# A change to a kernel

A Trainium2 kernel in raw Bass. Each change is traced through the code before it is run; then its result is given, and at the end why.

## The inputs

The reference program's inputs, by name, type and shape:

~~~text
L0_attn_x: float32 [4, 1024, 128]
L0_attn_in_proj_w: float32 [128, 512]
L0_attn_in_proj_b: float32 [512]
L0_attn_conv_w: float32 [256, 1, 4]
L0_attn_conv_b: float32 [256]
L0_attn_x_proj_w: float32 [256, 288]
L0_attn_x_proj_b: float32 [288]
L0_attn_dt_proj_w: float32 [16, 256]
L0_attn_dt_proj_b: float32 [256]
L0_attn_D: float32 [256]
L0_attn_out_proj_w: float32 [256, 128]
L0_attn_out_proj_b: float32 [128]
L0_ffn_Wg: float32 [128, 8]
L0_ffn_bg: float32 [8]
L0_ffn_Wt: float32 [128, 1]
L0_ffn_bt: float32 [1]
L0_ffn_W1: float32 [8, 128, 512]
L0_ffn_b1: float32 [8, 512]
L0_ffn_W2: float32 [8, 512, 128]
L0_ffn_b2: float32 [8, 128]
L0_c: float32 [4, 128]
L0_wmod: float32 [128, 768]
L1_attn_qkv_w: float32 [384, 128]
L1_attn_out_w: float32 [128, 128]
L1_ffn_wqkv: float32 [2, 128, 1536]
L1_ffn_q_scale: float32 [2, 64]
L1_ffn_k_scale: float32 [2, 64]
L1_ffn_wo: float32 [2, 512, 128]
L1_ffn_ln_g: float32 [2, 128]
L1_ffn_ln_b: float32 [2, 128]
L1_ffn_w1: float32 [2, 128, 682]
L1_ffn_b1: float32 [2, 682]
L1_ffn_w2: float32 [2, 341, 128]
L1_ffn_b2: float32 [2, 128]
L1_c: float32 [4, 128]
L1_wmod: float32 [128, 768]
~~~

## The kernel

This version passes the check below. Parts that the changes do not touch are left out, as marked.

~~~python
from contextlib import ExitStack
import numpy as np
import concourse.bass as bass
from concourse import mybir
ALU = mybir.AluOpType
ACT = mybir.ActivationFunctionType
F32 = mybir.dt.float32
F16 = mybir.dt.float16
F32R = mybir.dt.float32r
AX_X = mybir.AxisListType.X
P = 128
NB = 4
L = 1024
T = NB * L
TILE = 512
PAIRS = T // (2 * TILE)
XCW = L + 4
# ... lines 18 to 20 left out
class PhaseMemory:
# ... lines 22 to 30 left out
    def sb(self, name, shape, dt=F32):
        return self.stack.enter_context(self.nc.sbuf_tensor(self.prefix + name, shape, dt))
    def ps(self, name, shape, dt=F32):
        return self.stack.enter_context(self.nc.psum_tensor(self.prefix + name, shape, dt))
    def sem(self, name):
        self.sems.append(self.nc.alloc_semaphore(name=self.prefix + name))
# ... lines 37 to 42 stand in the diff
    return engine.tensor_tensor(lo.bitcast(F32R), full, hi, ALU.subtract)
def product(nc, out, w, x, start, stop):
# ... lines 45 to 78 stand in the diff
        raw = m.sb("raw", [P, 6, NB])
        sign = m.sb("sign", [P, 2, NB])
# ... lines 81 to 86 left out
        with nc.Block() as block:
            @block.scalar
            def _(act):
                act.wait_ge(loaded, n_loads)
                nc.scalar.activation(silu_c[:, :], cT[:, :], ACT.Silu).then_inc(silu_done, 1)
            @block.tensor
            def _(pe):
                pe.wait_ge(silu_done, 1)
                for j in range(6):
                    last = nc.tensor.matmul(acc[:, j, :], wmod[:, j * P:(j + 1) * P], silu_c[:, :], start=True, stop=True)
                last.then_inc(mm_done, 1)
            @block.vector
            def _(dve):
# ... lines 100 to 103 left out
                nc.vector.tensor_scalar(mod[:, 1::3, :], raw[:, 1::3, :], 1.0, None, ALU.add).then_inc(step, 1)
                nc.vector.tensor_scalar(sign[:, :, :], raw[:, 2::3, :], 0.0, 2.0, ALU.is_ge, ALU.mult).then_inc(step, 1)
                nc.vector.scalar_tensor_tensor(out=size[:, :, :], in0=raw[:, 2::3, :], scalar=-1.0, in1=raw[:, 2::3, :],
                                               op0=ALU.mult, op1=ALU.max).then_inc(step, 1)
                dve.wait_ge(step, 5)
                nc.vector.tensor_scalar(size2[:, :, :], size[:, :, :], 0.25, None, ALU.max).then_inc(step, 1)
# ... lines 110 to 116 stand in the diff
        lnv = m.sb("lnv", [P, 2, TILE])
        rstd = m.sb("rstd", [P, 2, TILE])
        xn = m.sb("xn", [P, 2, TILE])
# ... lines 120 to 123 left out
        var_done = m.sem("var_done")
        ln_done = m.sem("ln_done")
# ... lines 126 to 131 stand in the diff
            @block.tensor
            def _(pe):
                def centre(t):
                    if t >= 4:
                        pe.wait_ge(xn_done, t - 3)
                    nc.tensor.matmul(cen[:, t % 4, :], center, x[:, tile(t)], start=True, stop=True).then_inc(cen_done, 1)
# ... lines 138 to 147 left out
            def _(act):
# ... lines 149 to 156 left out
                for t in range(NT):
# ... lines 158 to 166 left out
                    nc.scalar.activation(rstd[:, t % 2, :], lnv[:, t % 2, :], ACT.Exp, scale=-0.5).then_inc(rstd_done, 1)
            @block.vector
            def _(dve):
                for t in range(NT):
                    b = t * TILE // L
                    dve.wait_ge(rstd_done, t + 1)
                    if t >= 2:
# ... lines 174 to 185 stand in the diff
        xc = m.sb("xc", [P, 2, 2 * XCW])
# ... lines 187 to 210 left out
        with nc.Block() as block:
            @block.tensor
            def _(pe):
# ... lines 214 to 218 left out
                def x_proj(t, j):
                    for k in range(3):
                        out = p_xp[0:32, 0, :] if k == 0 else p_xp[:, k, :]
                        lo, hi = (0, 32) if k == 0 else (32 + (k - 1) * P, 32 + k * P)
# ... lines 223 to 331 left out
            def _(pool):
                for t in range(NT):
                    pool.wait_ge(soft_done, 2 * t + 2)
                    nc.gpsimd.tensor_tensor(delta[:, :, cols(t)], delta[:, :, cols(t)], soft[:, :, :], ALU.add).then_inc(sum_out, 1)
                    pool.wait_ge(sum_out, t + 1)
                    pool.wait_ge(xp_out, 3 * t + 6)
                    nc.gpsimd.tensor_tensor(w[:, :, cols(t)], u[:, :, cols(t)], delta[:, :, cols(t)], ALU.mult).then_inc(w_out, 1)
            @block.sync
            def _(sp):
                for j in range(2):
                    nc.sync.sem_inc(B_out[j], 16)
                for p in range(PAIRS):
                    for j in range(2):
                        sp.wait_ge(xp_out, 3 * (2 * p + j) + 4)
                        sp.dma_start(B_dram[:, cols(2 * p + j)], dsB[16:32, j, :]).then_inc(B_out[j], 16)
                for j in range(2):
                    sp.wait_ge(B_out[j], 16 * (PAIRS + 1))
def mamba_scan(nc, tag, W, x, u, delta, w, zs, B_dram, ident, mod):
    NG = 4
    CH = NS // NG
    ND = 2
    NI = 3
    NT = 2
    U = 2 * NS
# ... lines 356 to 373 left out
        y_done = m.sem("y_done")
# ... lines 375 to 390 left out
            def _(sp):
                sp.dma_start(out_w[:, :, :], W["out_w"]).then_inc(out_w_in, 16)
                for b in range(NB):
                    for q in range(CH):
                        n = CH * b + q
                        if n >= 2:
                            sp.wait_ge(inp_done, 8 * (n - 1))
                        sp.dma_start(Bb[:, q % 2, :, :], B_dram[q * NG:(q + 1) * NG, b * L:(b + 1) * L].partition_broadcast(P)
                                     ).then_inc(B_in[q % 2], 16)
            @block.scalar
            def _(act):
                nc.scalar.preload_act_table_set(LN_EXP)
                for b in range(NB):
                    for k, (q, c, n, i) in enumerate(units):
                        wait_ring(act, place(b, k))
                        nc.scalar.activation(ring[place(b, k) % ND][:, :], delta[:, c, b * L:(b + 1) * L], ACT.Exp,
                                             scale=-float(n + 1)).then_inc(dec_done, 1)
                        if k == 23:
                            act.wait_ge(init_done, 3)
                            nc.scalar.activation(x[:, b * L:(b + 1) * L], x[:, b * L:(b + 1) * L], ACT.Identity,
                                                 bias=gate_b[:, b:b + 1]).then_inc(xb_done, 1)
            @block.gpsimd
            def _(pool):
                for b in range(NB):
                    for k, (q, c, n, i) in enumerate(units):
                        at = U * b + k
                        pool.wait_ge(B_in[q % 2], 32 * b + 16 * (q // 2) + 16)
                        if at >= NI:
                            pool.wait_ge(st_done, at - NI + 1)
                        nc.gpsimd.tensor_tensor(inp[:, at % NI, :], w[:, c, b * L:(b + 1) * L], Bb[:, q % 2, i, :], ALU.mult).then_inc(inp_done, 1)
# ... lines 421 to 482 left out
def moe_gate(nc, tag, h, gate_w, gate_b, ident, w_dram, to_split, weights_loaded, n_loads):
    E, NT = 8, T // P
# ... lines 485 to 493 left out
        gate = m.sb("gate", [P, NT, E])
# ... lines 495 to 506 left out
        hi_done = m.sem("hi_done")
        lo_done = m.sem("lo_done")
        with nc.Block() as block:
            @block.scalar
            def _(act):
                with nc.scalar.Fori(0, PAIRS) as p:
                    for j in range(2):
                        act.wait_ge(lg_mm, 2 * p + j + 1)
                        nc.scalar.activation(hs[:, j, :], h[:, cols(2 * p + j)], ACT.Copy).then_inc(hs_done, 1)
                act.wait_ge(step, 2)
                nc.scalar.activation(ex[:, :, :], gate[:, :, :], ACT.Exp).then_inc(exp_done, 1)
                nc.scalar.activation(ez[:, :], lg[:, :, E], ACT.Exp, scale=-1.0).then_inc(exp_done, 1)
# ... lines 519 to 580 left out
            def _(pool):
                for n, (full, hi, lo) in enumerate(to_split):
                    pool.wait_ge(hi_done, n + 1)
                    lower(nc.gpsimd, lo, full, hi).then_inc(lo_done, 1)
            @block.sync
            def _(sp):
                sp.wait_ge(wT_done, 3)
                sp.dma_start(w_dram.rearrange("p (e t) k -> (e t) p k", e=E), wT[:, :, :]).then_inc(stored, 16)
                sp.wait_ge(stored, 16)
def moe(nc, tag, x, h, w1, b1, w2, b2, w_dram, mod):
    E, K = 8, 4
    NT = T // TILE
    U = NT * E
# ... lines 594 to 610 left out
        hi_done = m.sem("hi_done")
        hi_act_done = m.sem("hi_act_done")
        lo_done = m.sem("lo_done")
        h_hi_done = m.sem("h_hi_done")
        h_done = m.sem("h_done")
# ... lines 616 to 620 left out
        x_done = m.sem("x_done")
        A = len(ON_ACT)
        def tile(t):
            return slice(t * TILE, (t + 1) * TILE)
        with nc.Block() as block:
            @block.sync
            def _(sp):
                for t in range(NT):
                    p, j = divmod(t, 2)
                    if t >= 2:
                        sp.wait_ge(mul_done, E * (t - 1))
                        sp.wait_ge(b_done, t - 1)
                    src = w_dram[p:p + 1, :, :].rearrange("p (e t) k -> (p e) (t k)", e=E)[:, j * TILE:(j + 1) * TILE]
                    sp.dma_start(wb[:, j, :, :], src.partition_broadcast(P)).then_inc(w_in[j], 16)
                    sp.dma_start(wT[:, j, :], src).then_inc(w_in[j], 16)
# ... lines 636 to 739 left out
QT = P
# ... lines 741 to 748 left out
MASKED = -1e30
# ... lines 750 to 759 left out
def rope_qkv(nc, tag, h, qkv_w, rope, qs, k_first, v, vgc, blk, parts, filled, loads, clears):
    NT = T // TILE
# ... lines 762 to 765 left out
        hi = m.sb("hi", [P, 2, 2, TILE])
        lo = m.sb("lo", [P, 2, 2, TILE])
# ... lines 768 to 777 left out
        hi_done = m.sem("hi_done")
        lo_done = m.sem("lo_done")
# ... lines 780 to 782 left out
        written = [m.sem(f"written{j}") for j in range(2)]
        def tile(t):
            return slice(t * TILE, (t + 1) * TILE)
# ... lines 786 to 877 left out
def band_attention(nc, tag, qs, k_first, v, vgc, blk, head_mask, cm, ident, qx, kst, parts, q_in, k_in, oT):
    W2 = 2 * QT
    RT, RP = 3, 6
# ... lines 881 to 1186 left out
def out_project(nc, tag, x, oT, w, mod_gate):
    with PhaseMemory(nc, tag) as m:
        p_o = m.ps("p_o", [P, 2, 512])
        mm_done = m.sem("mm_done")
        x_done = m.sem("x_done")
        with nc.Block() as block:
            @block.tensor
            def _(pe):
                with nc.tensor.Fori(0, PAIRS) as p:
                    for j in range(2):
                        pe.wait_ge(x_done, 2 * p + j + 1)
                        nc.tensor.matmul(p_o[:, j, :], w, oT[:, cols(2 * p + j)],
                                         start=True, stop=True).then_inc(mm_done, 1)
            @block.vector
            def _(dve):
                nc.vector.sem_inc(x_done, 2)
                with nc.vector.Fori(0, PAIRS) as p:
                    for j in range(2):
                        dve.wait_ge(mm_done, 2 * p + j + 1)
                        xt = x[:, cols(2 * p + j)]
                        nc.vector.scalar_tensor_tensor(out=xt, in0=p_o[:, j, :], scalar=mod_gate(p), in1=xt, op0=ALU.mult,
                                                       op1=ALU.add).then_inc(x_done, 1)
HF = 8
DF = 64
WIN = 64
VF = HF * DF
HID = 341
HR = HID - 2 * P
HIDP = 352
LN_SCALE = 65536.0
# ... lines 1217 to 1239 stand in the diff
    NH2 = 2 * NI
    RP = 3
    blocks, zsel, sel8 = dc[:, 0:P], dc[:, P:P + 32], dc[:, P + 32:P + 40]
    with PhaseMemory(nc, tag) as m:
        q = m.sb("q", [P, 4, L])
        k = m.sb("k", [P, 4, WIN + L])
        v = m.sb("v", [P, NI, VF])
        v_mid = m.sb("v_mid", [P, NI, VF])
        oT = m.sb("oT", [P, 4, L])
        sh_hi = m.sb("sh_hi", [P, 2, TILE])
        sh_lo = m.sb("sh_lo", [P, 2, TILE])
# ... lines 1251 to 1265 left out
        bank = [m.ps(f"bank{n}", [P, 512]) for n in range(8)]
        init = m.sem("init")
        parts_hi = m.sem("parts_hi")
        parts_done = m.sem("parts_done")
# ... lines 1270 to 1296 left out
        y_done = m.sem("y_done")
# ... lines 1298 to 1301 left out
            return H // 2 % NI, H % 2
# ... lines 1303 to 1308 stand in the diff
                        sp.wait_ge(v_done, NI * b + 4 * j + 4)
                        if b > 0:
                            sp.wait_ge(av_done, NH2 * (b - 1) + 2 * min(4 * j + 5, NI))
                        if b == 0 and j == 0:
                            sp.wait_ge(init, 2)
                        sp.dma_start(v_mid[WIN:P, t0:t0 + 4, :], v[0:WIN, t0:t0 + 4, :]).then_inc(mid_in[j], 16)
                        sp.dma_start(v_mid[0:WIN, t0 + 1:t1 + 1, :], v[WIN:P, t0:t1, :]).then_inc(mid_in[j], 16)
            @block.tensor
            def _(pe):
                def project(u):
# ... lines 1319 to 1327 left out
                    for a in range(2):
                        last = product(nc, bank[2 * a + n % 2][:, :], [w[:, 2 * z + a, r * P:(r + 1) * P] for w in W["qk"]],
# ... lines 1330 to 1340 left out
                def squares_q(b, j):
# ... lines 1342 to 1346 left out
                    for r in range(4):
                        last = nc.tensor.matmul(bank[6][32 * r:32 * r + 32, :], zsel, sqq[:, r, :], start=True, stop=True)
# ... lines 1349 to 1365 left out
                def scores(H):
# ... lines 1367 to 1376 left out
                    for rr in range(2):
                        r = 2 * hf + rr
                        for z in range(2):
                            rows = slice(z * WIN, (z + 1) * WIN)
                            for e in range(2):
                                c0 = i * QT + e * WIN
                                last = nc.tensor.matmul(bank[2 * hf + z][e * WIN:(e + 1) * WIN, rr * KW:(rr + 1) * KW],
                                                        q[rows, r, c0:c0 + WIN], k[rows, r, c0:c0 + KW], start=True, stop=True)
                    last.then_inc(s_done, 1)
                def turn(H):
# ... lines 1387 to 1392 left out
                    for p in range(2):
                        pe.wait_ge(pn_done, 2 * H + p + 1)
                        for c in (2 * p, 2 * p + 1):
                            last = turn_block(bank[4 + hf], c, pr[:, H % RP, c, :])
# ... lines 1397 to 1399 left out
                def values(H):
# ... lines 1401 to 1410 left out
                    for rr in range(2):
                        r = 2 * hf + rr
                        for e in range(2):
                            for z in range(2):
                                hd, c0 = 2 * r + z, (2 * rr + z) * QT + e * WIN
                                last = nc.tensor.matmul(
                                    bank[6 + g % 2][z * WIN:(z + 1) * WIN, r * QT + e * WIN:r * QT + (e + 1) * WIN],
                                    (v if e else v_mid)[:, i, hd * DF:(hd + 1) * DF], prT[:, hf, c0:c0 + WIN],
                                    start=True, stop=True)
                    last.then_inc(av_done, 1)
                def output(b, j):
                    pe.wait_ge(oc_done, NI * b + 4 * j + 4)
                    pe.wait_ge(max_done, 4 * NH2 * (b + 1))
                    for r in range(4):
# ... lines 1425 to 1430 stand in the diff
                            value_product(b, t)
# ... lines 1432 to 1560 left out
            def _(dve):
                def split(b, j, part):
                    if part == 0:
# ... lines 1564 to 1573 stand in the diff
                    dve.wait_ge(pq_done, u + 1)
                    if u >= 2:
# ... lines 1576 to 1578 left out
                    for a in (1, 0):
                        if a == 0:
                            dve.wait_ge(sq_done, u + 1)
                        last = nc.vector.scalar_tensor_tensor(
                            out=turned[:, u % 2, a, :], in0=bank[2 * a + u % 2][:, :],
                            scalar=W["scales"][:, 2 * z + a:2 * z + a + 1],
                            in1=tables[:, 2 * z + a, j * TILE:(j + 1) * TILE], op0=ALU.mult, op1=ALU.mult)
                    last.then_inc(turned_done, 1)
                def scale(ku):
# ... lines 1588 to 1626 left out
                def evacuate(H):
# ... lines 1628 to 1631 left out
                    else:
                        dve.wait_ge(qt_mm, 2 * (H // NH2) + 2)
# ... lines 1634 to 1646 stand in the diff
                    for n in range(NU):
                        if n + 1 < NU:
# ... lines 1649 to 1651 left out
                        if n % 2 == 1 and n > 1:
                            scale((u0 + n) // 2 - 1)
                    scale((u0 + NU) // 2 - 1)
# ... lines 1655 to 1675 left out
            def _(pool):
                def add(u):
# ... lines 1678 to 1680 left out
                    if z == 0:
                        if n == 0 and b > 0:
                            pool.wait_ge(s_done, NH2 * b)
                        dst = q[:, r, j * TILE:(j + 1) * TILE]
                    else:
                        if u // 2 >= 4:
                            pool.wait_ge(k_done, u // 2 - 3)
                        dst = tsum[:, u // 2 % 4, :]
                    nc.gpsimd.tensor_tensor(dst, turned[:, u % 2, 0, :], turned[:, u % 2, 1, :], ALU.add).then_inc(sum_done, 1)
                def divide(H, p):
                    part = pr[:, H % RP, 2 * p:2 * p + 2, :]
# ... lines 1692 to 1697 stand in the diff
                    for n in range(NU):
                        add(u0 + n)
# ... lines 1700 to 1706 stand in the diff
        w1 = [m.sb(f"w1_{z}", [P, 2 * HIDP]) for z in ("hi", "lo")]
        w2 = [m.sb(f"w2_{z}", [P, 3, P]) for z in ("hi", "lo")]
# ... lines 1709 to 1711 left out
        xn = m.sb("xn", [P, TILE])
# ... lines 1713 to 1719 left out
        p_c = m.ps("p_c", [P, 2, 512])
        p_v = m.ps("p_v", [P, 512])
        p_u = m.ps("p_u", [P, 4, 512])
        p_d = m.ps("p_d", [P, 512])
        cen_mm = m.sem("cen_mm")
# ... lines 1725 to 1734 left out
        y_done = m.sem("y_done")
        fhi_done = m.sem("fhi_done")
        flo_done = m.sem("flo_done")
        hhi_done = m.sem("hhi_done")
# ... lines 1739 to 1751 stand in the diff
                        pe.wait_ge(ln_done, t)
                    nc.tensor.matmul(p_v[:, :], mean, sq[:, t % 2, :], start=True, stop=True).then_inc(var_mm, 1)
                def up(t, r):
# ... lines 1755 to 1757 left out
                    for a in range(2):
                        c0 = a * HIDP + r * P
                        last = product(nc, p_u[0:HW[r], 2 * (u % 2) + a, :], [w[:, c0:c0 + HW[r]] for w in w1],
                                       (fh_hi[:, t % 2, :], fh_lo[:, t % 2, :]), True, True)
                    last.then_inc(up_mm, 1)
# ... lines 1763 to 1787 left out
            def _(act):
                def square(t):
                    act.wait_ge(cen_mm, t + 1)
                    if t >= 2:
                        act.wait_ge(var_mm, t - 1)
                    nc.scalar.activation(sq[:, t % 2, :], p_c[:, t % 2, :], ACT.Square).then_inc(sq_done, 1)
                def inverse_deviation(t):
# ... lines 1795 to 1798 left out
                    nc.scalar.activation(lnv[:, :], p_v[:, :], ACT.Ln, bias=eps_col).then_inc(ln_done, 1)
                    act.wait_ge(ln_done, t + 1)
# ... lines 1801 to 1806 stand in the diff
                inverse_deviation(1)
                square(2)
                for t in range(NT):
                    for r in range(3):
# ... lines 1811 to 1814 left out
                        nc.scalar.activation(gg[0:HW[r], u % 2, :], p_u[0:HW[r], 2 * (u % 2) + 1, :], ACT.Gelu,
                                             bias=W["b1"][0:HW[r], 3 + r:4 + r]).then_inc(gelu_done, 1)
                    if t + 2 < NT:
# ... lines 1818 to 1823 stand in the diff
                    dve.wait_ge(rstd_done, t + 1)
                    if t >= 1:
                        dve.wait_ge(fh_done, t)
                    nc.vector.tensor_tensor(xn[:, :], p_c[:, t % 2, :], rstd[:, t % 2, :], ALU.mult).then_inc(xn_done, 1)
# ... lines 1828 to 1830 left out
                    nc.vector.tensor_scalar(fh[:, :], xn[:, :], W["ln"][:, 0:1], W["ln"][:, 1:2],
                                            ALU.mult, ALU.add).then_inc(fh_done, 1)
# ... lines 1833 to 1838 left out
                def gated(t, r):
# ... lines 1840 to 1843 left out
                    nc.vector.scalar_tensor_tensor(out=hm[0:HW[r], r, :], in0=p_u[0:HW[r], 2 * (u % 2), :],
                                                   scalar=W["b1"][0:HW[r], r:r + 1], in1=gg[0:HW[r], u % 2, :],
                                                   op0=ALU.add, op1=ALU.mult).then_inc(hm_done, 1)
                    dve.wait_ge(hm_done, u + 1)
                    if t >= 2:
                        dve.wait_ge(down_mm, u - 5)
# ... lines 1850 to 1857 stand in the diff
                normalise(0)
                normalise(1)
                for t in range(NT):
                    for r in range(3):
                        gated(t, r)
                    if t > 0:
# ... lines 1864 to 1872 stand in the diff
                lower(nc.gpsimd, w2[1][:, :, :], W["w2"][:, :, :], w2[0][:, :, :]).then_inc(wlo_done, 1)
                for t in range(NT):
                    for r in range(3):
                        u = 3 * t + r
                        pool.wait_ge(hhi_done, u + 1)
                        if t >= 2:
# ... lines 1879 to 1901 stand in the diff
        def _(sp):
            sp.wait_ge(loaded, n)
def load_weights(nc, mem, vecs0, d):
# ... lines 1905 to 1907 left out
    loaded = mem.sem("w_loaded")
    with nc.Block() as block:
        @block.sync
        def _(sp):
            sp.dma_start(in_w[:, :], d["in_w"]).then_inc(loaded, 16)
            sp.dma_start(xp_w[:, :, :], d["xp_w"]).then_inc(loaded, 16)
            sp.dma_start(dt_w[:, :], d["dt_w"]).then_inc(loaded, 16)
# ... lines 1915 to 1920 left out
def build(nc, d, out):
    with PhaseMemory(nc, "k_") as g:
        consts = g.sb("consts", [P, 3 * P])
        vecs0 = g.sb("vecs0", [P, 28])
        eps_col = g.sb("eps_col", [P, 1])
        one_col = g.sb("one_col", [P, 1])
        norm_bias = g.sb("norm_bias", [P, 1])
        ln_bias = g.sb("ln_bias", [P, 1])
        mod0 = g.sb("mod0", [P, 6, NB])
        mod1 = g.sb("mod1", [P, 6, NB])
# ... lines 1931 to 1939 left out
                def _(sp):
                    for n in range(2):
                        sp.dma_start(cT[n][:, :], d[f"c{n}T"]).then_inc(mod_loaded[n], 16)
                        sp.dma_start(wmod[n][:, :], d[f"wmod{n}"]).then_inc(mod_loaded[n], 16)
                    sp.dma_start(consts[:, :], d["consts"]).then_inc(x_loaded, 16)
                    sp.dma_start(vecs0[:, :], d["vecs0"]).then_inc(x_loaded, 16)
                    sp.dma_start(x[:, :], d["xT"]).then_inc(x_loaded, 16)
                @block.vector
                def _(dve):
                    nc.vector.memset(eps_col[:, :], EPS).then_inc(constants_set, 1)
                    nc.vector.memset(one_col[:, :], 1.0).then_inc(constants_set, 1)
                    nc.vector.memset(norm_bias[:, :], 0.5 * float(np.log(LN_SCALE))).then_inc(constants_set, 1)
                    nc.vector.memset(ln_bias[:, :], LN_BIAS).then_inc(constants_set, 1)
            for n, mod in enumerate((mod0, mod1)):
                modulation(nc, f"m{n}_", cT[n], wmod[n], mod_loaded[n], 32, mod)
        center, mean, ident = (consts[:, n * P:(n + 1) * P] for n in range(3))
# ... lines 1956 to 1969 left out
        with PhaseMemory(nc, "b_") as b:
            w1 = [b.sb(f"w1_{z}", [P, 8, 4 * P]) for z in ("hi", "lo")]
            w2 = [b.sb(f"w2_{z}", [P, 8, 4, P]) for z in ("hi", "lo")]
# ... lines 1973 to 1975 left out
            w_dram = nc.dram_tensor("w_scratch", [PAIRS, 64, P], F32, kind="Internal").ap()
# ... lines 1977 to 1983 left out
                    def _(sp):
                        sp.dma_start(gw[:, :], d["gate"]).then_inc(gate_loaded, 16)
                        sp.dma_start(w1_full[:, :, :], d["W1"]).then_inc(moe_loaded, 16)
                        sp.dma_start(w2_full[:, :, :, :], d["W2"]).then_inc(moe_loaded, 16)
                        sp.dma_start(b2[:, :], d["b2"]).then_inc(moe_loaded, 16)
                        sp.wait_ge(gate_loaded, 16)
# ... lines 1990 to 1994 left out
        with PhaseMemory(nc, "c_") as c:
# ... lines 1996 to 2004 left out
            parts = nc.dram_tensor("qk_scratch", [2, HB, ROWS, T], F32, kind="Internal").ap()
# ... lines 2006 to 2011 left out
            def clear_queries(n, e):
# ... lines 2013 to 2019 stand in the diff
                    clear_queries(0, e).then_inc(cleared, 1)
            clears = {t: [(clear_queries, 1), (clear_queries, 2), (clear_keys, 1)][t // 2] for t in range(6)}
            def load_first(sp, done):
                load_keys(sp, parts, kst, 0, k_in)
                load_queries(sp, parts, qx, 0, q_in)
            def load_later(sp, done):
                sp.wait_ge(done, 8)
                for n in (1, 2):
                    load_queries(sp, parts, qx, n, q_in)
            with PhaseMemory(nc, "ch_") as ch:
                h = ch.sb("h", [P, T])
                qkv_w = ch.sb("qkv_w", [P, 5 * P])
                rope = ch.sb("rope", [P, 4, L])
                with nc.Block() as block:
                    @block.sync
                    def _(sp):
                        for dst, name in ((qkv_w[:, :], "qkv_w"), (rope[:, :, :], "rope"), (cm[:, :], "cm"),
                                          (out_w[:, :], "out_w1"), (cc[:, :], "cc")):
                            sp.dma_start(dst, d[name]).then_inc(c_loaded, 16)
                        for r in range(2):
                            sp.dma_start(parts[r, :, 0:2, :], d["fill"][r:r + 1, :, :].to_broadcast([HB, 2, T])
                                         ).then_inc(filled, 16)
                layernorm(nc, "ln3_", x, h, center, mean, eps_col[:, :], mod1[:, 1, :], mod1[:, 0, :], clear_first)
                wait_for(nc, c_loaded, 80)
                rope_qkv(nc, "rq_", h, qkv_w, rope, qs, k_first, v, vgc, blk, parts, filled,
                         {2: load_first, 4: load_later}, clears)
# ... lines 2046 to 2053 stand in the diff
            qk_w = [dd.sb(f"qk_w_{z}", [P, 4, 4 * P]) for z in ("hi", "lo")]
            v_w = [dd.sb(f"v_w_{z}", [P, 4 * P]) for z in ("hi", "lo")]
            wo_w = dd.sb("wo_w", [P, 4, P])
            w1_w = dd.sb("w1_w", [P, 2 * HIDP])
            w2_w = dd.sb("w2_w", [P, 3, P])
            dv = [dd.sb(f"dv{n}", [P, 13]) for n in range(2)]
            W = [{"qk": qk_w, "v": [w[:, :] for w in v_w], "wo": wo_w, "w1": w1_w, "w2": w2_w,
                  "scales": dv[n][:, 0:4], "b1": dv[n][:, 4:10], "ln": dv[n][:, 10:13]} for n in range(2)]
# ... lines 2062 to 2102 stand in the diff
    eye = np.eye(P, dtype=f)
    mean = np.full((P, P), 1.0 / P, f)
    def col(v):
        return c(v.reshape(-1, P).T)
# ... lines 2107 to 2143 left out
    half = np.arange(0, DF, 2, dtype=f)
# ... lines 2145 to 2149 left out
    scale = (base[None, :] ** ((tok - L // 2) / f(WIN // 2))[:, None]).astype(f)
    scale = np.concatenate([scale, scale], -1)
    sg = np.where(np.arange(DF) < DF // 2, f(-1), f(1))
    cs, sn = np.cos(fr), np.sin(fr) * sg
    tables = np.stack([np.tile(a.T, (2, 1)) for a in (cs * scale * f(8), sn * scale * f(8), cs / scale, sn / scale)], 1)
    f_dc = np.zeros((P, P + 32 + HF), f)
# ... lines 2156 to 2160 left out
    f_masks = np.full((P, 2, 2 * WIN), MASKED, f)
# ... lines 2162 to 2218 left out
    arrays = layout({k: np.asarray(v) for k, v in inputs.items()})
# ... lines 2220 to 2227 left out
~~~

## The check

Each version is built for the chip and then run in the instruction-level simulator with its race detector on. The run must end, and the outputs must be finite and agree with the reference within bounds. A version can fail by a data race, a semaphore race, a deadlock, NaN or inf, wrong values, a read of memory that it has not written, or a refusal by the build. The simulator fills memory that was never written with NaN and refuses most reads of bytes that still belong to an earlier tile.

## Change 1, to the kernel above

~~~diff
--- before.py
+++ after.py
@@ -37,6 +37,11 @@
         return self.sems[-1]
 def cols(t, n=TILE):
     return bass.ds(t * n, n)
+def token_shifted(y, t, half):
+    b, c0 = t // 2, t % 2 * TILE
+    return y[half * 64:half * 64 + 64, b, c0 + half:c0 + half + TILE]
+def inputs_of(y, t):
+    return y[:, t // 2, t % 2 * TILE:(t % 2 + 1) * TILE]
 def upper(engine, hi, full):
     return engine.tensor_copy(hi.bitcast(F32R), full)
 def lower(engine, lo, full, hi):
@@ -45,34 +50,6 @@
     for n, (i, j) in enumerate(((0, 0), (0, 1), (1, 0))):
         last = nc.tensor.matmul(out, w[i].bitcast(F32R), x[j].bitcast(F32R), start=start and n == 0, stop=stop and n == 2)
     return last
-def split_parts(nc, tag, arrays, loaded=None, n_loads=0):
-    with PhaseMemory(nc, tag) as m:
-        hi_done = m.sem("hi_done")
-        lo_done = m.sem("lo_done")
-        def pieces():
-            for arrays3 in arrays:
-                n = arrays3[0].shape[-1]
-                cut = n * 11 // 16
-                yield [a[:, 0:cut] for a in arrays3], [a[:, cut:n] for a in arrays3]
-        with nc.Block() as block:
-            @block.vector
-            def _(dve):
-                if loaded is not None:
-                    dve.wait_ge(loaded, n_loads)
-                n = 0
-                for (full, hi, lo), (full2, hi2, _lo2) in pieces():
-                    upper(nc.vector, hi2, full2).then_inc(hi_done, 1)
-                    upper(nc.vector, hi, full).then_inc(hi_done, 1)
-                    n += 2
-                    dve.wait_ge(hi_done, n)
-                    lower(nc.vector, lo, full, hi).then_inc(lo_done, 1)
-            @block.gpsimd
-            def _(pool):
-                n = 0
-                for _first, (full2, hi2, lo2) in pieces():
-                    pool.wait_ge(hi_done, n + 1)
-                    n += 2
-                    lower(nc.gpsimd, lo2, full2, hi2).then_inc(lo_done, 1)
 def modulation(nc, tag, cT, wmod, loaded, n_loads, mod):
     with PhaseMemory(nc, tag) as m:
         silu_c = m.sb("silu_c", [P, NB])
@@ -110,7 +87,8 @@
                 dve.wait_ge(step, 6)
                 nc.vector.scalar_tensor_tensor(out=mod[:, 2::3, :], in0=sign[:, :, :], scalar=-1.0, in1=size2[:, :, :],
                                                op0=ALU.add, op1=ALU.mult).then_inc(step, 1)
-def layernorm(nc, tag, x, h, center, mean, eps_col, scale, shift, beside=None):
+def layernorm(nc, tag, x, h, center, mean, eps_col, scale, shift, beside=None, split=(), loaded=None, n_loads=0,
+              shifted=False):
     NT = T // TILE
     with PhaseMemory(nc, tag) as m:
         sq = m.sb("sq", [P, 2, TILE])
@@ -126,6 +104,8 @@
         rstd_done = m.sem("rstd_done")
         xn_done = m.sem("xn_done")
         h_done = m.sem("h_done")
+        whi_done = m.sem("whi_done")
+        wlo_done = m.sem("wlo_done")
         def tile(t):
             return slice(t * TILE, (t + 1) * TILE)
         with nc.Block() as block:
@@ -174,12 +154,26 @@
                         dve.wait_ge(h_done, t - 1)
                     nc.vector.tensor_tensor(xn[:, t % 2, :], cen[:, t % 4, :], rstd[:, t % 2, :], ALU.mult).then_inc(xn_done, 1)
                     dve.wait_ge(xn_done, t + 1)
-                    nc.vector.tensor_scalar(h[:, tile(t)], xn[:, t % 2, :], scale[:, b:b + 1], shift[:, b:b + 1],
-                                            ALU.mult, ALU.add).then_inc(h_done, 1)
+                    if shifted:
+                        for half in (0, 1):
+                            rows = slice(half * 64, half * 64 + 64)
+                            last = nc.vector.tensor_scalar(token_shifted(h, t, half), xn[rows, t % 2, :], scale[rows, b:b + 1],
+                                                           shift[rows, b:b + 1], ALU.mult, ALU.add)
+                        last.then_inc(h_done, 1)
+                    else:
+                        nc.vector.tensor_scalar(h[:, tile(t)], xn[:, t % 2, :], scale[:, b:b + 1], shift[:, b:b + 1],
+                                                ALU.mult, ALU.add).then_inc(h_done, 1)
+                    if 0 <= t - 2 < len(split):
+                        if t == 2:
+                            dve.wait_ge(loaded, n_loads)
+                        upper(nc.vector, split[t - 2][1], split[t - 2][0]).then_inc(whi_done, 1)
             if beside is not None:
                 @block.gpsimd
                 def _(pool):
-                    beside()
+                    beside(pool)
+                    for n, (full, hi, lo) in enumerate(split):
+                        pool.wait_ge(whi_done, n + 1)
+                        lower(nc.gpsimd, lo, full, hi).then_inc(wlo_done, 1)
 def mamba_inputs(nc, tag, W, h, u, delta, w, zs, B_dram, one_col):
     NT = T // TILE
     with PhaseMemory(nc, tag) as m:
@@ -1217,23 +1211,7 @@
 LN_BIAS = 1e-26
 KW = 2 * WIN
 NORM_CAP = 1e12
-def shifted_copy(nc, tag, y, sh):
-    with PhaseMemory(nc, tag) as m:
-        done = m.sem("done")
-        zero = m.sem("zero")
-        with nc.Block() as block:
-            @block.scalar
-            def _(act):
-                for b in range(NB):
-                    lo = b * L
-                    nc.scalar.activation(sh[0:64, lo:lo + L], y[0:64, lo:lo + L], ACT.Copy).then_inc(done, 1)
-            @block.vector
-            def _(dve):
-                for b in range(NB):
-                    lo = b * L
-                    nc.vector.memset(sh[64:P, lo:lo + 1], 0.0).then_inc(zero, 1)
-                    nc.vector.tensor_copy(sh[64:P, lo + 1:lo + L], y[64:P, lo:lo + L - 1]).then_inc(done, 1)
-def local_attention(nc, tag, W, y, sh, tables, dc, ident, masks, norm_bias, ln_bias):
+def local_attention(nc, tag, W, loads, loaded, tables_loaded, y, tables, dc, ident, masks, norm_bias, ln_bias):
     NU = 16
     NI = L // QT
     NK = NU // 2
@@ -1303,6 +1281,8 @@
         with nc.Block() as block:
             @block.sync
             def _(sp):
+                for dst, src in loads:
+                    sp.dma_start(dst, src).then_inc(loaded, 16)
                 for b in range(NB):
                     for j in range(2):
                         t0, t1 = 4 * j, min(4 * j + 4, NI - 1)
@@ -1425,6 +1405,7 @@
                         last = nc.tensor.matmul(bank[j][:, :], W["wo"][:, r, :], oT[:, r, j * TILE:(j + 1) * TILE],
                                                 start=r == 0, stop=r == 3)
                     last.then_inc(wo_mm, 1)
+                pe.wait_ge(tables_loaded, 48)
                 for b in range(NB):
                     if b == 0:
                         for t in range(NI):
@@ -1564,10 +1545,10 @@
                         if b > 0:
                             dve.wait_ge(pq_done, NU * b - 8 + 8 * j)
                             dve.wait_ge(v_mm, NI * b)
-                        upper(nc.vector, sh_hi[:, j, :], sh[:, cols(2 * b + j)]).then_inc(parts_hi, 1)
+                        upper(nc.vector, sh_hi[:, j, :], inputs_of(y, 2 * b + j)).then_inc(parts_hi, 1)
                     else:
                         dve.wait_ge(parts_hi, 2 * b + j + 1)
-                        lower(nc.vector, sh_lo[:, j, :], sh[:, cols(2 * b + j)], sh_hi[:, j, :]).then_inc(parts_done, 1)
+                        lower(nc.vector, sh_lo[:, j, :], inputs_of(y, 2 * b + j), sh_hi[:, j, :]).then_inc(parts_done, 1)
                 def rotate(u):
                     b, n = divmod(u, NU)
                     j, z, r = unit(u)
@@ -1634,13 +1615,14 @@
                     nc.vector.tensor_copy(prT[:, hf, :], bank[4 + hf][:, :]).then_inc(ev_done[hf], 1)
                 def leave_output(b, j):
                     dve.wait_ge(wo_mm, 2 * b + j + 1)
-                    nc.vector.tensor_tensor(y[:, cols(2 * b + j)], bank[j][:, :], y[:, cols(2 * b + j)], ALU.add
-                                            ).then_inc(y_done, 1)
-                nc.vector.memset(k[:, :, 0:WIN], 0.0).then_inc(init, 1)
-                nc.vector.memset(v_mid[0:WIN, 0, :], 1.0).then_inc(init, 1)
+                    for half in (0, 1):
+                        yt = token_shifted(y, 2 * b + j, half)
+                        last = nc.vector.tensor_tensor(yt, bank[j][half * 64:half * 64 + 64, :], yt, ALU.add)
+                    last.then_inc(y_done, 1)
                 for j in range(2):
                     split(0, j, 0)
                     split(0, j, 1)
+                dve.wait_ge(tables_loaded, 48)
                 for b in range(NB):
                     u0, h0 = NU * b, NH2 * b
                     rotate(u0)
@@ -1692,6 +1674,8 @@
                     pool.wait_ge(rs_done, 2 * H + p + 1)
                     nc.gpsimd.tensor_tensor(part, part, rs[:, H % 2, 2 * p:2 * p + 2].unsqueeze(2).to_broadcast([P, 2, QT]),
                                             ALU.mult).then_inc(pn_done, 1)
+                nc.gpsimd.memset(k[:, :, 0:WIN], 0.0).then_inc(init, 1)
+                nc.gpsimd.memset(v_mid[0:WIN, 0, :], 1.0).then_inc(init, 1)
                 pool.wait_ge(init, 2)
                 for b in range(NB):
                     u0, h0 = NU * b, NH2 * b
@@ -1700,7 +1684,8 @@
                     for H in range(h0, h0 + NH2):
                         divide(H, 0)
                         divide(H, 1)
-def feed_forward(nc, tag, W, loaded, n_loads, y, sh, center, mean, eps_col):
+def feed_forward(nc, tag, W, loaded, n_loads, y, center, mean, eps_col, loads=(), parts_loaded=None, split=(), x=None,
+                 gate=None, out=None):
     NT = T // TILE
     HW = (P, P, HR)
     with PhaseMemory(nc, tag) as m:
@@ -1739,13 +1724,29 @@
         hlo_done = m.sem("hlo_done")
         whi_done = m.sem("whi_done")
         wlo_done = m.sem("wlo_done")
+        nhi_done = m.sem("nhi_done")
+        nlo_done = m.sem("nlo_done")
+        z_done = m.sem("z_done")
+        x_done = m.sem("x_done")
+        written = m.sem("written")
+        if x is not None:
+            z = m.sb("z", [P, 2, TILE])
         with nc.Block() as block:
+            @block.sync
+            def _(sp):
+                for dst, src in loads:
+                    sp.dma_start(dst, src).then_inc(parts_loaded, 16)
+                if x is not None:
+                    for t in range(NT):
+                        sp.wait_ge(x_done, t + 1)
+                        sp.dma_start(out[:, cols(t)], x[:, cols(t)]).then_inc(written, 16)
+                    sp.wait_ge(written, 16 * NT)
             @block.tensor
             def _(pe):
                 def centre(t):
                     if t >= 2:
                         pe.wait_ge(xn_done, t - 1)
-                    nc.tensor.matmul(p_c[:, t % 2, :], center, sh[:, cols(t)], start=True, stop=True).then_inc(cen_mm, 1)
+                    nc.tensor.matmul(p_c[:, t % 2, :], center, inputs_of(y, t), start=True, stop=True).then_inc(cen_mm, 1)
                 def variance(t):
                     pe.wait_ge(sq_done, t + 1)
                     if t >= 1:
@@ -1801,6 +1802,15 @@
                     if t >= 2:
                         act.wait_ge(xn_done, t - 1)
                     nc.scalar.activation(rstd[:, t % 2, :], lnv[:, :], ACT.Exp, scale=-0.5).then_inc(rstd_done, 1)
+                def gate_result(t):
+                    act.wait_ge(y_done, t + 1)
+                    if t >= 2:
+                        act.wait_ge(x_done, t - 1)
+                    for half in (0, 1):
+                        rows = slice(half * 64, half * 64 + 64)
+                        last = nc.scalar.activation(z[rows, t % 2, :], token_shifted(y, t, half), ACT.Copy,
+                                                    scale=gate[rows, t // 2:t // 2 + 1])
+                    last.then_inc(z_done, 1)
                 square(0)
                 square(1)
                 inverse_deviation(0)
@@ -1818,6 +1828,10 @@
                         inverse_deviation(t + 2)
                     if t + 3 < NT:
                         square(t + 3)
+                    if x is not None and t > 0:
+                        gate_result(t - 1)
+                if x is not None:
+                    gate_result(NT - 1)
             @block.vector
             def _(dve):
                 def normalise(t):
@@ -1850,8 +1864,12 @@
                     upper(nc.vector, hm_hi[0:HW[r], t % 2, r, :], hm[0:HW[r], r, :]).then_inc(hhi_done, 1)
                 def leave_down(t):
                     dve.wait_ge(down_mm, 3 * t + 3)
-                    nc.vector.scalar_tensor_tensor(out=y[:, cols(t)], in0=p_d[:, :], scalar=W["ln"][:, 2:3],
-                                                   in1=y[:, cols(t)], op0=ALU.add, op1=ALU.add).then_inc(y_done, 1)
+                    for half in (0, 1):
+                        rows = slice(half * 64, half * 64 + 64)
+                        yt = token_shifted(y, t, half)
+                        last = nc.vector.scalar_tensor_tensor(out=yt, in0=p_d[rows, :], scalar=W["ln"][rows, 2:3], in1=yt,
+                                                              op0=ALU.add, op1=ALU.add)
+                    last.then_inc(y_done, 1)
                 dve.wait_ge(loaded, n_loads)
                 upper(nc.vector, w1[0][:, :], W["w1"][:, :]).then_inc(whi_done, 1)
                 upper(nc.vector, w2[0][:, :, :], W["w2"][:, :, :]).then_inc(whi_done, 1)
@@ -1864,9 +1882,16 @@
                         leave_down(t - 1)
                     if t + 2 < NT:
                         normalise(t + 2)
+                    if 0 <= t - 2 < len(split):
+                        if t == 2:
+                            dve.wait_ge(parts_loaded, 16 * len(loads))
+                        upper(nc.vector, split[t - 2][1], split[t - 2][0]).then_inc(nhi_done, 1)
                 leave_down(NT - 1)
             @block.gpsimd
             def _(pool):
+                def add_result(t):
+                    pool.wait_ge(z_done, t + 1)
+                    nc.gpsimd.tensor_tensor(x[:, cols(t)], x[:, cols(t)], z[:, t % 2, :], ALU.add).then_inc(x_done, 1)
                 pool.wait_ge(whi_done, 1)
                 lower(nc.gpsimd, w1[1][:, :], W["w1"][:, :], w1[0][:, :]).then_inc(wlo_done, 1)
                 pool.wait_ge(whi_done, 2)
@@ -1879,23 +1904,15 @@
                             pool.wait_ge(down_mm, u - 5)
                         lower(nc.gpsimd, hm_lo[0:HW[r], t % 2, r, :], hm[0:HW[r], r, :], hm_hi[0:HW[r], t % 2, r, :]
                               ).then_inc(hlo_done, 1)
-def add_gated(nc, tag, x, y, gate, out):
-    with PhaseMemory(nc, tag) as m:
-        done = m.sem("done")
-        written = m.sem("written")
-        with nc.Block() as block:
-            @block.vector
-            def _(dve):
-                for b in range(NB):
-                    xb = x[:, b * L:(b + 1) * L]
-                    nc.vector.scalar_tensor_tensor(out=xb, in0=y[:, b * L:(b + 1) * L], scalar=gate[:, b:b + 1], in1=xb,
-                                                   op0=ALU.mult, op1=ALU.add).then_inc(done, 1)
-            @block.sync
-            def _(sp):
-                for b in range(NB):
-                    sp.wait_ge(done, b + 1)
-                    sp.dma_start(out[:, b * L:(b + 1) * L], x[:, b * L:(b + 1) * L]).then_inc(written, 16)
-                sp.wait_ge(written, 16 * NB)
+                    if 0 <= t - 2 < len(split):
+                        full, hi, lo = split[t - 2]
+                        pool.wait_ge(nhi_done, t - 1)
+                        lower(nc.gpsimd, lo, full, hi).then_inc(nlo_done, 1)
+                    if x is not None and t > 1:
+                        add_result(t - 2)
+                if x is not None:
+                    add_result(NT - 2)
+                    add_result(NT - 1)
 def wait_for(nc, loaded, n):
     with nc.Block() as block:
         @block.sync
@@ -2013,7 +2030,7 @@
                 return nc.gpsimd.memset(qx[:, n, 4 * e:4 * e + 4, :], 0.0)
             def clear_keys(n, e):
                 return nc.gpsimd.memset(kst[:, n, e, :], 0.0)
-            def clear_first():
+            def clear_first(pool):
                 for e in range(4):
                     clear_keys(0, e).then_inc(cleared, 1)
                 for e in range(4):
@@ -2046,8 +2063,7 @@
             band_attention(nc, "ba_", qs, k_first, v, vgc, blk, cc[:, 0:HB], cm, ident, qx, kst, parts, q_in, k_in, qs)
             out_project(nc, "op_", x, qs, out_w[:, :], lambda p: mod1[:, 2, bass.ds(p, 1)])
         with PhaseMemory(nc, "d_") as dd:
-            y = dd.sb("y", [P, T])
-            sh = dd.sb("sh", [P, T])
+            y = dd.sb("y", [P, NB, L + 1])
             tables = dd.sb("tables", [P, 4, L])
             dc = dd.sb("dc", [P, P + 32 + HF])
             masks = dd.sb("masks", [P, 2, 2 * WIN])
@@ -2062,41 +2078,40 @@
             attention_loaded = [dd.sem(f"attention_loaded{n}") for n in range(2)]
             ff_loaded = [dd.sem(f"ff_loaded{n}") for n in range(2)]
             tables_loaded = dd.sem("tables_loaded")
-            def load(arrays, loaded):
+            first_cleared = dd.sem("first_cleared")
+            def attention_parts(scope):
+                qk_full, v_full = scope.sb("qk_full", [P, 4, 4 * P]), scope.sb("v_full", [P, 4 * P])
+                split = [(qk_full[:, n, :], *(w[:, n, :] for w in qk_w)) for n in range(4)]
+                return qk_full, v_full, split + [(v_full[:, :], *(w[:, :] for w in v_w))]
+            def attention_loads(n, qk_full, v_full):
+                return ((qk_full[:, :, :], d[f"f_qk{n}"]), (v_full[:, :], d[f"f_v{n}"]), (wo_w[:, :, :], d[f"f_wo{n}"]),
+                        (dv[n][:, :], d[f"f_dv{n}"]))
+            def ff_loads(n):
+                return ((w1_w[:, :], d[f"f_w1{n}"]), (w2_w[:, :, :], d[f"f_w2{n}"]))
+            def clear_first_tokens(pool):
+                nc.gpsimd.memset(y[64:P, :, 0:1], 0.0).then_inc(first_cleared, 1)
+                pool.wait_ge(first_cleared, 1)
+            def attention(n):
+                local_attention(nc, f"at{n}_", W[n], ff_loads(n), ff_loaded[n], tables_loaded, y, tables, dc, ident, masks,
+                                norm_bias[:, :], ln_bias[:, :])
+            with PhaseMemory(nc, "dw0_") as scope:
+                qk_full, v_full, split = attention_parts(scope)
                 with nc.Block() as block:
                     @block.sync
                     def _(sp):
-                        for dst, name in arrays:
-                            sp.dma_start(dst, d[name]).then_inc(loaded, 16)
-            def attention_weights(n):
-                scope = PhaseMemory(nc, f"dw{n}_")
-                qk_full, v_full = scope.sb("qk_full", [P, 4, 4 * P]), scope.sb("v_full", [P, 4 * P])
-                load(((qk_full[:, :, :], f"f_qk{n}"), (v_full[:, :], f"f_v{n}"), (wo_w[:, :, :], f"f_wo{n}"),
-                      (dv[n][:, :], f"f_dv{n}")), attention_loaded[n])
-                return scope, [[a[:, :, :].rearrange("q a b -> q (a b)") for a in (qk_full, *qk_w)],
-                               [a[:, :] for a in (v_full, *v_w)]]
-            def ff_weights(n):
-                load(((w1_w[:, :], f"f_w1{n}"), (w2_w[:, :, :], f"f_w2{n}")), ff_loaded[n])
-            scope, to_split = attention_weights(0)
-            with scope:
-                load(((tables[:, :, :], "f_tables"), (dc[:, :], "f_dc"), (masks[:, :, :], "f_masks")), tables_loaded)
-                layernorm(nc, "ln4_", x, y, center, mean, eps_col[:, :], mod1[:, 4, :], mod1[:, 3, :])
-                split_parts(nc, "wp0_", to_split, attention_loaded[0], 64)
-            for n in range(2):
-                ff_weights(n)
-                shifted_copy(nc, f"sa{n}_", y, sh)
-                wait_for(nc, tables_loaded, 48)
-                local_attention(nc, f"at{n}_", W[n], y, sh, tables, dc, ident, masks, norm_bias[:, :],
-                                ln_bias[:, :])
-                shifted_copy(nc, f"sf{n}_", y, sh)
-                if n == 0:
-                    scope, to_split = attention_weights(1)
-                    with scope:
-                        feed_forward(nc, "ff0_", W[0], ff_loaded[0], 32, y, sh, center, mean, eps_col[:, :])
-                        split_parts(nc, "wp1_", to_split, attention_loaded[1], 64)
-                else:
-                    feed_forward(nc, "ff1_", W[1], ff_loaded[1], 32, y, sh, center, mean, eps_col[:, :])
-            add_gated(nc, "ag_", x, y, mod1[:, 5, :], out)
+                        for dst, src in attention_loads(0, qk_full, v_full):
+                            sp.dma_start(dst, src).then_inc(attention_loaded[0], 16)
+                        for dst, name in ((tables[:, :, :], "f_tables"), (dc[:, :], "f_dc"), (masks[:, :, :], "f_masks")):
+                            sp.dma_start(dst, d[name]).then_inc(tables_loaded, 16)
+                layernorm(nc, "ln4_", x, y, center, mean, eps_col[:, :], mod1[:, 4, :], mod1[:, 3, :], clear_first_tokens,
+                          split, attention_loaded[0], 64, shifted=True)
+            attention(0)
+            with PhaseMemory(nc, "dw1_") as scope:
+                qk_full, v_full, split = attention_parts(scope)
+                feed_forward(nc, "ff0_", W[0], ff_loaded[0], 32, y, center, mean, eps_col[:, :],
+                             attention_loads(1, qk_full, v_full), attention_loaded[1], split)
+            attention(1)
+            feed_forward(nc, "ff1_", W[1], ff_loaded[1], 32, y, center, mean, eps_col[:, :], x=x, gate=mod1[:, 5, :], out=out)
 def layout(i):
     f = np.float32
     c = np.ascontiguousarray
~~~

### Trace

1. The hunks in order.
- New helpers `token_shifted(y, t, half)` and `inputs_of(y, t)` on a three-dimensional `y`; `split_parts` is removed.
- `layernorm` gains `split`, `loaded`, `n_loads`, `shifted`, the semaphores `whi_done` and `wlo_done`, two half-height writes of `h`, and `beside(pool)`.
- `shifted_copy` is removed. `local_attention` loses `sh`, gains `loads` on SP and `tables_loaded` waits on PE and DVE, reads `inputs_of(y, ..)`, writes `y` in two halves, and moves the memsets of `k` and `v_mid` to Pool.
- `feed_forward` loses `sh`, gains an SP block, `z`, five semaphores, `gate_result` on ACT, `add_result` on Pool and weight splits. `add_gated` is removed.
- `build` makes `y` `[P, NB, L + 1]`, drops `sh`, and rewires loads, waits and calls.

2. Indices of `y`. For t=0, half 0 writes partitions 0-63, columns 0..511; half 1 writes 64-127, columns 1..512. For t=1 these are 512..1023 and 513..1024. For t=7, b=3 and the last column is 1024, the last of 1025. `inputs_of` reads columns 0..511 or 512..1023 on all 128 partitions, so the upper half delivers the previous token, as `sh` did. Upper column 0 must be zero: `nc.gpsimd.memset(y[64:P, :, 0:1], 0.0)` does that in the ln4 block, and Pool waits `first_cleared`. Lower column 1024 is never written, but no slice reaches it: half 0 ends at 1023. Shape and initialisation agree.

3. `layernorm` splits. NT=8 and `split` has five entries, so t=2..6 cover indices 0..4. At t=2 DVE waits `attention_loaded[0]` >= 64, which is four DMAs of 16 (qk, v, wo, dv). `upper` gets (hi, full) in the right order, and Pool waits `whi_done` n+1 before `lower`. The splits hang under `beside is not None`, and ln4 passes `clear_first_tokens`. `clear_first(pool)` now takes the argument. The half writes increment `h_done` once, on the second; the reuse wait `h_done, t - 1` keeps its count. Operands `xn[rows]`, `scale[rows]`, `shift[rows]` and the output all start at partition 0 or 64 together, so no quadrant mismatch arises.

4. Attention in place. Could `leave_output(b, 0)`, writing upper column 512, spoil the input of tile 2b+1, which reads column 512? Both accesses are on DVE. For b=0 both splits run before the batch loop. For a later b, the split lines shown wait for the previous batch's projections; their call site is left out. An output of batch b needs `av_done` products for the batch's heads, and those need q, k and v from both tiles: `pe.wait_ge(oc_done, NI * b + 4 * j + 4)` and `max_done, 4 * NH2 * (b + 1)` demand all 16 head steps of the batch. Both splits of b therefore precede either output of b. Other batches use other rows of dimension 1, which are disjoint bytes.

5. The moved memsets. Pool writes `k[:, :, 0:WIN]` and `v_mid[0:WIN, 0, :]`, then `pool.wait_ge(init, 2)` before its first `add`. Does PE still follow them? Every `sum_done` comes after that wait, and the rotated q values that `scores` reads are `add` outputs written by Pool. So a PE wait reaching those sums also covers the memset; the exact wait lines in `scores` are left out. For `v_mid`, SP waits `init` 2 before its first DMA, whose `mid_in` feeds the values, and probabilities derive from scores as well. The DMAs write `[WIN:P, ...]` and `[0:WIN, t0 + 1:...]`, disjoint from the memset. Pool touches only SBUF here.

6. The removed `wait_for(nc, tables_loaded, 48)`. DVE uses `tables` in `rotate`, after its new wait; the earlier splits use only `y`. PE uses `dc` and waits first of all. `masks` is read in left-out lines. Scores come from PE after its wait, so a consumer of scores that adds masks is ordered through PE. Three DMAs of 16 make 48, and in the second attention the semaphore already holds it.

7. Weight loads. `ff_loads(n)` start inside `local_attention`, and `feed_forward` DVE waits 32 for two DMAs. `attention_loads(1)` start inside ff0, overwriting `wo_w`, whose last reader was attention 0, and filling `dv[1]`. DVE waits `16 * len(loads)` = 64 at t=2. The splits at t=2..6 write `qk_w` and `v_w`, last read in attention 0. Pool's `nhi_done, t - 1` gives 1..5, which matches.

8. `feed_forward` in place: `leave_down(t - 1)` writes upper columns c0+1..c0+512 of its tile. For t=1 the last is column 512, which `centre(1)` reads. Is that read finished? DVE runs `leave_down(0)` in trip 1, after `normalise(1)`, which waited `rstd_done` >= 2. ACT produced that after `square(1)` waited `cen_mm` >= 2. So the matmul had completed, by completion semaphores rather than queue order. For t=2, tile 1 belongs to batch 0 and `centre(2)` reads batch 1, disjoint. t=7 repeats t=1 with `rstd_done` >= 8. This closes the overlap.

9. Final gating, looking for a cycle. ACT trip t=1: Gelu for t=1, then `gate_result(0)` waits `y_done` 1. DVE reaches `leave_down(0)` after `gated(1, r)`, which need Gelus already issued and Pool's lowers of tile 0. `down_mm` 3 needs Pool's lowers of tile 0, in Pool trip 0. Pool trip 2 does `add_result(0)`, waiting `z_done` 1. Trip t=4: `gate_result(3)` waits `x_done` 2, i.e. `add_result(1)` in Pool trip 3, which needs `gate_result(1)` from ACT trip 2. At the end `gate_result(7)` waits `x_done` 6, which is `add_result(5)` in Pool trip 7; then Pool finishes 6 and 7. No cycle. SP waits `x_done` t+1, and `written` reaches 128 = 16 * 8.

10. Races around `z` and `y`: slot t%2 is rewritten only after `x_done` t-1. `gate_result(t-1)` reads upper columns ending at c0, while `leave_down(t)` begins at c0+1; disjoint. `leave_down` increments `y_done` on its second half; VectorE's queue is strict FIFO, per the Trainium skill's tensor-engine page, and its vector page says the next op does not start until the pipe empties, so the increment covers both reads of `p_d`.

11. Legality and space. ACT Copy takes a `[64, 1]` scale: the Trainium skill's ScalarE page lists scale as an immediate or a per-partition pointer operand, though it does not discuss Copy separately. `z` costs 4 KiB while `sh` returned 16 KiB. `bank[j][64:128]` and `p_d[rows]` are single PSUM inputs.

12. Weighing. No fault was found. The riskiest new access is the one-column overlap in `feed_forward`, closed by `dve.wait_ge(rstd_done, t + 1)`. The remaining doubt lies in the left-out waits in `scores` and the mask lines, and in the builder's handling of Copy with a pointer scale. The forecast is a pass.

Verdict before the run: it passes the check (chance of passing: 83 in 100).

### Result

The version passed the check. It also gave the right result on a Trainium2 chip.

## Why change 1 passed

A near version failed with a data race:

~~~text
RaceCondition: Serialization hazard (Pool instruction with Q7 core 0 writing SBUF partitions 64-79 then Pool instruction with Q7 core 4 writing SBUF partitions 64-79): the earlier instruction is Pool instruction #423 and engine Pool is only synchronized with Pool instructions through #422 when the current instruction issues; two Q7 cores both reading, or both writing, the same 16 SBUF partitions at the same time can corrupt data and hang the Pool engine (seen on trn2 hardware). Make the Pool engine wait for the earlier instruction's completion before it issues the current one.
Earlier instruction:
[cut]
~~~

From that version to this one:

~~~diff
--- before.py
+++ after.py
@@ -171,5 +171,5 @@
                 @block.gpsimd
                 def _(pool):
-                    beside()
+                    beside(pool)
                     for n, (full, hi, lo) in enumerate(split):
                         pool.wait_ge(whi_done, n + 1)
@@ -2031,5 +2031,5 @@
             def clear_keys(n, e):
                 return nc.gpsimd.memset(kst[:, n, e, :], 0.0)
-            def clear_first():
+            def clear_first(pool):
                 for e in range(4):
                     clear_keys(0, e).then_inc(cleared, 1)
@@ -2079,4 +2079,5 @@
             ff_loaded = [dd.sem(f"ff_loaded{n}") for n in range(2)]
             tables_loaded = dd.sem("tables_loaded")
+            first_cleared = dd.sem("first_cleared")
             def attention_parts(scope):
                 qk_full, v_full = scope.sb("qk_full", [P, 4, 4 * P]), scope.sb("v_full", [P, 4 * P])
@@ -2088,6 +2089,7 @@
             def ff_loads(n):
                 return ((w1_w[:, :], d[f"f_w1{n}"]), (w2_w[:, :, :], d[f"f_w2{n}"]))
-            def clear_first_tokens():
-                nc.gpsimd.memset(y[64:P, :, 0:1], 0.0)
+            def clear_first_tokens(pool):
+                nc.gpsimd.memset(y[64:P, :, 0:1], 0.0).then_inc(first_cleared, 1)
+                pool.wait_ge(first_cleared, 1)
             def attention(n):
                 local_attention(nc, f"at{n}_", W[n], ff_loads(n), ff_loaded[n], tables_loaded, y, tables, dc, ident, masks,
~~~

The narrow place is the Pool stream in `layernorm` for `ln4_`. `nc.gpsimd.memset(y[64:P, :, 0:1], 0.0)` starts at partition 64, so Q7 core 0 writes partitions 64-79. The next Pool compute, the first `lower(nc.gpsimd, lo, full, hi)`, covers 128 partitions from 0, so there core 4 writes 64-79. The deciding rule comes from the message: two Q7 cores both reading, or both writing, the same 16 partitions at once can corrupt data and hang Pool. The Trainium skill's GPSIMD page gives the ground: consecutive Pool instructions are not a barrier between the cores.

The bytes differ (`y` against a weight part), so ordering by address does not reveal it. `pool.wait_ge(whi_done, n + 1)` waits for DVE, not for the memset. `.then_inc(first_cleared, 1)` with `pool.wait_ge(first_cleared, 1)` makes Pool wait for the memset's completion.

The near version lacks exactly that pair. Its message names core 0, then core 4, on partitions 64-79, with Pool synchronised only through #422 and the earlier instruction being #423. The message's list is cut, so the pair is likely this memset and the first `lower`.

In `local_attention` both moved memsets start at partition 0, so they share one core map.

The trace in hindsight. The forecast was right, but by an incomplete cause. Step 2 noted "Pool waits `first_cleared`" only under initialisation and never asked which Q7 cores write partitions 64-79. Step 12 then ranked the `feed_forward` overlap as riskiest; the near run shows the Pool pair was one line from failing. Two steps are loosely worded. Step 3 hangs the splits under `beside is not None`, but only Pool's `lower` half stands there; DVE's `upper` runs regardless. Step 5 says SP waits `init` 2 before its first DMA, but SP now issues the `loads` first, so the wait precedes only its first `v_mid` DMA. Neither changes a conclusion.

Step 10 rests on a partial citation: the vector page adds that a next op that is not held starts earlier. By that page's held model the second half, starting in another quadrant, is held, so the conclusion stands. Steps 4, 5 and 6 lean on left-out lines. The pass settles the doubt about Copy with a pointer scale for the builder and simulator; the chip run also gave the right result.

To carry over. When a Pool instruction starting at a partition other than 0 is placed before one starting at 0, map each operand's partitions to Q7 cores and look for a wait that covers the earlier instruction's completion, or an explicit drain of Pool, even if their bytes are disjoint.
